# A change to a kernel

A Trainium2 kernel in Tile for eight cores. Each change is traced through the code before it is run; then its result is given, and at the end why.

## The inputs

From the reference program:

~~~python
kernel_name = 'mk_prb_d1_jaxref_r4_0e6463'
~~~

The reference program's inputs, by name, type and shape, before any split over the cores:

~~~text
L0_attn_x: bfloat16 [4, 2048, 256]
L0_attn_Wq: bfloat16 [256, 256]
L0_attn_Wk: bfloat16 [256, 256]
L0_attn_Wv: bfloat16 [256, 256]
L0_attn_Wo: bfloat16 [256, 256]
L0_ffn_w_gate: bfloat16 [704, 256]
L0_ffn_w_up: bfloat16 [704, 256]
L0_ffn_w_down: bfloat16 [256, 704]
~~~

## The kernel

This version passes the check below.

~~~python
import numpy as np
from concourse import mybir
import concourse.bass as bass
F32 = mybir.dt.float32
BF16 = mybir.dt.bfloat16
F16 = mybir.dt.float16
ACT = mybir.ActivationFunctionType
ALU = mybir.AluOpType
AX = mybir.AxisListType
GROUPS = [list(range(8))]
def input_shard_spec():
    ab = ("core_a", "core_b")
    abh = ("core_a", "core_b", "hbm")
    return {
        "L0_attn_x": (ab, None, None),
        "L0_ffn_w_gate": (abh, None),
        "L0_ffn_w_up": (abh, None),
        "L0_ffn_w_down": ("hbm", ab),
    }
def _tables():
    inv = 1.0 / 10000.0 ** (np.arange(8, dtype=np.float64) / 8)
    cos = np.zeros((2, 128, 2048), np.float16)
    sin = np.zeros((2, 128, 2048), np.float16)
    smask = np.zeros((2, 64, 128), np.float32)
    for h in range(2):
        pos = np.zeros(2048)
        for kb in range(16):
            i = np.arange(64)
            pos[kb * 128 : kb * 128 + 64] = 128 * kb + 2 * i + h
            pos[kb * 128 + 64 : kb * 128 + 128] = 128 * kb + 2 * i + 1 - h
        ang = pos[None, :] * inv[:, None]
        for d in range(16):
            sg = -1.0 if d < 8 else 1.0
            for hd in range(8):
                cos[h, hd * 16 + d] = np.cos(ang[d % 8])
                sin[h, hd * 16 + d] = sg * np.sin(ang[d % 8])
        kp = pos[:128]
        qp = pos[:64]
        ok = kp[:, None] <= qp[None, :]
        smask[h] = np.where(ok.T, 0.0, -65000.0)
    return cos, sin, smask
def _banks(qa, qb):
    kbs = [(kb, max(64 * kb, qa), qb) for kb in range(qb // 64)]
    if qa == 0:
        kbs = kbs[1:] + kbs[:1]
    total = sum(q1 - q0 for _, q0, q1 in kbs) // 64
    n = -(-total // 8)
    widths = [64 * (total * (i + 1) // n - total * i // n) for i in range(n)]
    widths.sort()
    out = []
    todo = list(kbs)
    for w in widths:
        row, c = [], 0
        while c < w:
            kb, q0, q1 = todo.pop(0)
            q2 = min(q1, q0 + w - c)
            row.append((kb, c, q0, q2))
            c += q2 - q0
            if q2 < q1:
                todo.insert(0, (kb, q2, q1))
        for r in range(4):
            out.append((w, [(r, *x) for x in row]))
    return out
def _units(banks, sizes):
    units = []
    i = 0
    while i < len(banks):
        n = next(sizes)
        units.append((n, banks[i : i + n]))
        i += n
    return units
def kernel(tc, ins, outs):
    nc = tc.nc
    x = ins["L0_attn_x"]
    out = outs[0]
    V, S, G, T = nc.vector, nc.scalar, nc.gpsimd, nc.tensor
    U16, U32, I32 = mybir.dt.uint16, mybir.dt.uint32, mybir.dt.int32
    cos_np, sin_np, sm_np = _tables()
    import itertools
    import ml_dtypes
    d_cs = nc.inline_tensor(np.stack([cos_np, sin_np], axis=2), "c_cs")
    sm4 = np.concatenate([sm_np.reshape(2, 2, 32, 128).transpose(0, 2, 1, 3)] * 4, axis=1)
    smx = np.concatenate([sm4.reshape(2, 128, 256), np.concatenate([sm_np, sm_np], axis=1)], axis=2)
    d_sm = nc.inline_tensor(smx.astype(np.float16), "c_sm")
    d_idh = nc.inline_tensor(np.eye(128, dtype=np.float16), "c_idh")
    d_idb = nc.inline_tensor(np.eye(128).astype(ml_dtypes.bfloat16), "c_idb")
    blk = np.zeros((128, 8 + 128), np.float32)
    for i in range(128):
        blk[i, i // 16] = 2.86**2 / 256.0
    for i in range(64):
        blk[i, 8 + 32 * (i // 16)] = 2.86**2 / 256.0
    d_blk = nc.inline_tensor(blk, "c_blk")
    pid = nc.sync.partition_id()
    par = nc.sync.snap(pid % 2)
    from contextlib import ExitStack
    with ExitStack() as es:
        pool = lambda name, bufs=1, **k: es.enter_context(tc.sbuf_pool(name=name, bufs=bufs, **k))
        per = pool("per")
        ps_a = es.enter_context(tc.psum_pool(name="ps_a", bufs=1))
        ps_b = es.enter_context(tc.psum_pool(name="ps_b", bufs=1))
        ps_pv = es.enter_context(tc.psum_pool(name="ps_pv", bufs=1))
        ps_m = es.enter_context(tc.psum_pool(name="ps_m", bufs=2))
        tmp = pool("tmp", 2)
        ppool = pool("ppool", 2)
        fpool = pool("fpool", 2)
        load = [0.0]
        def mm(o, w, r, tile_position=None, **k):
            load[0] += r.free_size() * w.partition_size() * min(1.0, max(w.free_size(), 32) / 128) / 128
            if tile_position is not None:
                k["tile_position"] = tile_position
            T.matmul(o, w, r, **k)
        def tr(o, i, d):
            load[0] += i.partition_size() * i.partition_size() / 128
            T.transpose(o, i, d)
        wz = per.tile([128, 512], BF16, name="wz")
        V.memset(wz[:].bitcast(U32), 0)
        one64 = per.tile([128, 64], BF16, name="one64")
        V.memset(one64[:], 1.0)
        def warm(n, ps):
            for _ in range(n):
                mm(ps, wz[:, 0:128], wz[:, 0 : ps.free_size()], start=True, stop=True)
        xs = per.tile([128, 2, 8, 256], BF16, name="xs")
        xv = x[0, :, :].rearrange("(t p two) c -> two p t c", p=128, two=2)
        cs = per.tile([128, 2, 2048], F16, name="cs")
        cosT, sinT = cs[:, 0, :], cs[:, 1, :]
        idh = per.tile([128, 128], F16, name="idh")
        idb = per.tile([128, 128], BF16, name="idb")
        smt = per.tile([128, 3, 128], F16, name="smt")
        sm16 = smt[:, 2, :]
        blkm = per.tile([128, 136], F32, name="blkm")
        wload = {}
        def load_x(t0, n):
            nc.sync.dma_start(out=xs[:, 0, t0 : t0 + n, :], in_=xv[bass.ds(par, 1), :, t0 : t0 + n, :].squeeze(0))
            nc.sync.dma_start(out=xs[:, 1, t0 : t0 + n, :], in_=xv[bass.ds(1 - par, 1), :, t0 : t0 + n, :].squeeze(0))
        def load_w(n, eng):
            w = per.tile([128, 2, 256], BF16, name="w" + n)
            eng.dma_start(out=w[:], in_=ins["L0_attn_W" + n][:, :].rearrange("(m p) c -> p m c", p=128))
            wload[n] = w
        load_x(0, 2)
        nc.scalar.dma_start(out=idb[:], in_=d_idb[:, :])
        load_w("k", nc.scalar)
        load_x(2, 2)
        load_w("q", nc.scalar)
        nc.scalar.dma_start(out=idh[:], in_=d_idh[:, :])
        load_w("v", nc.scalar)
        nc.sync.dma_start(out=cs[:, :, 0:1024], in_=d_cs[bass.ds(par, 1), :, :, 0:1024].squeeze(0))
        nc.sync.dma_start(out=blkm[:], in_=d_blk[:, :])
        nc.sync.dma_start(out=smt[:].rearrange("p a k -> p (a k)"), in_=d_sm[bass.ds(par, 1), :, :].squeeze(0))
        wsh = per.tile([128, 688], BF16, name="wsh")
        G.memset(wsh[:].bitcast(U32), 0)
        hold = []
        def late_loads():
            z = hold[0][0:1, 0:1].bitcast(F32)
            for dst in (wsh[0:1, 0:1], wsh[0:1, 512:513], xs[0:1, 0, 4, 0:1], xs[0:1, 1, 4, 0:1]):
                V.tensor_scalar(dst, z, 0.0, None, ALU.mult)
            load_x(4, 4)
            nc.sync.dma_start(out=wsh[0:88, 0:256], in_=ins["L0_ffn_w_gate"][:, :])
            nc.sync.dma_start(out=wsh[0:88, 256:512], in_=ins["L0_ffn_w_up"][:, :])
            nc.sync.dma_start(out=wsh[:, 512:688], in_=ins["L0_ffn_w_down"][:, :])
            nc.sync.dma_start(out=cs[:, :, 1024:2048], in_=d_cs[bass.ds(par, 1), :, :, 1024:2048].squeeze(0))
            load_w("o", nc.sync)
        Kaug = [per.tile([128, 2048], F16, name=f"Kaug{g}") for g in range(4)]
        Qz = [per.tile([128, 1024], F16, name=f"Qz{g}") for g in range(4)]
        Vt = per.tile([128, 16, 16, 32], BF16, name="Vt")
        ONES16 = 0x3C003C00
        for g in range(2):
            G.memset(Kaug[g][:].bitcast(U32), ONES16)
            G.memset(Qz[g][:].bitcast(U32), 0)
        vt32 = Vt[:].rearrange("p b h d -> p (b h d)").bitcast(U32).rearrange("p (x d) -> p x d", d=16)
        G.memset(vt32[:, 0:128, 8:16], 0x3F803F80)
        for g in range(2, 4):
            G.memset(Kaug[g][:].bitcast(U32), ONES16)
            G.memset(Qz[g][:].bitcast(U32), 0)
        G.memset(vt32[:, 128:256, 8:16], 0x3F803F80)
        wT = {}
        def wtr(n, pp=None):
            pst = (pp or ps_m).tile([128, 2, 256], BF16, name="pst", tag="m" if pp is None else "pv")
            for kc in range(2):
                for m in range(2):
                    tr(pst[:, kc, m * 128 : m * 128 + 128], wload[n][:, m, kc * 128 : kc * 128 + 128], idb[:])
            wt = per.tile([128, 2, 256], BF16, name="wT" + n)
            S.copy(wt[:], pst[:])
            wT[n] = wt[:]
            if n in ("k", "q"):
                wr = per.tile([128, 2, 16, 2, 8], BF16, name="wR" + n)
                pv = pst[:].rearrange("p k (h two d) -> p k h two d", two=2, d=8)
                for a in range(2):
                    S.copy(
                        wr[:, :, :, a, :].rearrange("p k h d -> p (k h) d"),
                        pv[:, :, :, 1 - a, :].rearrange("p k h d -> p (k h) d"),
                    )
                wT[n + "r"] = wr[:].rearrange("p k h two d -> p k (h two d)")
        st = per.tile([128, 2, 8, 6], F32, name="st")
        rstd = per.tile([128, 2, 8], F32, name="rstd")
        nmr = per.tile([128, 2, 8], F32, name="nmr")
        xno = per.tile([128, 8, 256], F16, name="xno")
        xnT = per.tile([128, 2, 2048], F16, name="xnT", tag="xnT_acc")
        def ln_stats(t):
            for o in range(2):
                V.bn_stats(st[:, o, t, :], xs[:, o, t, :])
        def ln_comb(t0, n, fill=()):
            sl = slice(t0, t0 + n)
            f = lambda i: st[:, :, sl, i]
            sm_ = tmp.tile([128, 2, n], F32, name="ln_sm", tag=f"ln_sm{n}")
            dm = tmp.tile([128, 2, n], F32, name="ln_dm", tag=f"ln_dm{n}")
            sv = tmp.tile([128, 2, n], F32, name="ln_sv", tag=f"ln_sv{n}")
            fill = list(fill)
            def gap():
                if fill:
                    fill.pop(0)()
            V.tensor_tensor(dm[:], f(1), f(4), ALU.subtract)
            V.tensor_tensor(sv[:], f(2), f(5), ALU.add)
            V.tensor_tensor(sm_[:], f(1), f(4), ALU.add)
            V.scalar_tensor_tensor(dm[:], dm[:], 0.25, dm[:], ALU.mult, ALU.mult)
            V.tensor_scalar(sv[:], sv[:], 1.0 / 256.0, 1e-5, ALU.mult, ALU.add)
            gap()
            V.tensor_tensor(sv[:], sv[:], dm[:], ALU.add)
            gap()
            r = rstd[:, :, sl]
            V.tensor_scalar(r.bitcast(I32), sv[:].bitcast(I32), -0.5, float(0x5F3759DF), ALU.mult, ALU.add)
            gap()
            for _ in range(2):
                V.tensor_tensor(dm[:], r, r, ALU.mult)
                gap()
                V.scalar_tensor_tensor(dm[:], dm[:], -0.5, sv[:], ALU.mult, ALU.mult)
                gap()
                V.scalar_tensor_tensor(r, dm[:], 1.5, r, ALU.add, ALU.mult)
            V.scalar_tensor_tensor(nmr[:, :, sl], sm_[:], -0.5, r, ALU.mult, ALU.mult)
            for f_ in fill:
                f_()
        def xn_tr(t, eng, act, pp=None):
            ps = (pp or ps_m).tile([128, 2, 2, 2, 64], F16, name="psx", tag="m" if pp is None else "pv")
            for o in range(2):
                if o == 0:
                    xn = xno[:, t, :]
                else:
                    xn = tmp.tile([128, 256], F16, name="xn", bufs=4)[:]
                V.tensor_scalar(xn, xs[:, o, t, :], rstd[:, o, t : t + 1], nmr[:, o, t : t + 1], ALU.mult, ALU.add)
                for kc in range(2):
                    tr(ps[:, kc, :, o, :], xn[:, kc * 128 : kc * 128 + 128], idh[:])
            dst = xnT[:, :, t * 256 : t * 256 + 256]
            src = ps[:].rearrange("p k a o i -> p k (a o i)")
            if act:
                S.copy(dst, src)
            else:
                V.tensor_copy(dst, src)
        KQd = per.tile([128, 2, 3072], F16, name="KQd", tag="KQd_every")
        Kd = [KQd[:, m, 0:2048] for m in range(2)]
        Qd = [KQd[:, m, 2048:3072] for m in range(2)]
        own = lambda ap: ap.rearrange("p (b o i) -> p b o i", o=2, i=64)[:, :, 0, :]
        aqs = {}
        def proj(n, m, c, act, banks=None, late=None):
            t1 = tmp.tile([128, 512], F16, name="rp1")
            t2 = tmp.tile([128, 512], F16, name="rp2")
            if n == "k":
                cc, sn = cosT[:, 512 * c : 512 * c + 512], sinT[:, 512 * c : 512 * c + 512]
                dst = Kd[m][:, 512 * c : 512 * c + 512]
                r = lambda ap: ap
            else:
                cc, sn = own(cosT[:, 1024 * c : 1024 * c + 1024]), own(sinT[:, 1024 * c : 1024 * c + 1024])
                dst = Qd[m][:, 512 * c : 512 * c + 512]
                r = lambda ap: ap.rearrange("p (b i) -> p b i", i=64)
            def half(v):
                w = (wT[n], wT[n + "r"])[v]
                ps = ps_m.tile([128, 512], F32, name="psq", tag="m") if banks is None else banks[v]
                for kc in range(2):
                    if n == "k":
                        rhs = xnT[:, kc, 512 * c : 512 * c + 512]
                    else:
                        rhs = own(xnT[:, kc, 1024 * c : 1024 * c + 1024])
                    mm(ps[:], w[:, kc, 128 * m : 128 * m + 128], rhs, start=kc == 0, stop=kc == 1)
                tt = (t1, t2)[v]
                if v == 1 and act:
                    tb = tmp.tile([128, 512], F16, name="rp3")
                    S.copy(tb[:], ps[:])
                    V.tensor_tensor(r(tt[:]), r(tb[:]), sn, ALU.mult)
                else:
                    V.tensor_tensor(r(tt[:]), r(ps[:]), (cc, sn)[v], ALU.mult)
            half(0)
            yield
            half(1)
            V.tensor_tensor(dst, t1[:], t2[:], ALU.add)
            if n == "q":
                aq = tmp.tile([128, 512], BF16, name="aq")
                if late is not None:
                    S.activation(aq[:], dst, ACT.Square)
                else:
                    V.tensor_tensor(aq[:], dst, dst, ALU.mult)
                aqs[m, c] = aq
            cl = slice(512 * c, 512 * c + 512)
            def spread(gg):
                for r_ in range(4):
                    src = (Kd if n == "k" else Qd)[m][64 * gg + 16 * r_ : 64 * gg + 16 * r_ + 16, cl]
                    dst = (Kaug if n == "k" else Qz)[2 * m + gg][32 * r_ + 1 : 32 * r_ + 17, cl]
                    (nc.gpsimd if r_ % 2 else nc.sync).dma_start(out=dst, in_=src)
            spread(0)
            if late is None:
                spread(1)
            else:
                late.append(lambda: spread(1))
        def set_c(src, m, c0, c1, gs=(0, 1)):
            for gg in gs:
                nc.sync.dma_start(out=Qz[2 * m + gg][0::32, c0:c1], in_=src[4 * gg : 4 * gg + 4, :])
        wc = [None, None]
        kas = {}
        def ksum(m, act):
            ka = tmp.tile([128, 1], F32, name="ka")
            jk = tmp.tile([128, 256], F32, name="jk", bufs=1)
            k0 = Kd[m][:, 0:256]
            if act:
                S.activation(jk[:], k0, ACT.Square, accum_out=ka[:])
            else:
                V.scalar_tensor_tensor(jk[:], k0, 1.0, k0, ALU.mult, ALU.mult, accum_out=ka[:])
            kas[m] = ka
        def cvec(m, c, fast=None):
            if c == 0:
                w = per.tile([128, 136], BF16, name=f"wc{m}")
                V.tensor_scalar(w[:], blkm[:], kas[m][:], None, ALU.mult)
                wc[m] = w[:, 0:8]
                if fast:
                    ps = fast.tile([128, 512], F32, name="pscf", tag="s")
                    mm(ps[:], w[:, 8:136], aqs[m, c][:], start=True, stop=True)
                    rt = tmp.tile([128, 512], I32, name="rtf", tag="rp3f", bufs=1)
                    V.tensor_scalar(rt[:], ps[:].bitcast(I32), 0.5, float((127 << 22) - 2**31), ALU.mult, ALU.add)
                    hold.append(rt)
                    for r in range(4):
                        dst, src = Qz[0][32 * r : 32 * r + 1, 64:512], rt[32 * r : 32 * r + 1, 64:512].bitcast(F32)
                        if r % 2:
                            S.copy(dst, src)
                        else:
                            V.tensor_copy(dst, src)
            aq = aqs[m, c]
            ps = ps_m.tile([128, 4, 8], F32, name="psc", tag="m")
            for qt in range(4):
                mm(ps[:, qt, :], aq[:, 128 * qt : 128 * qt + 128], wc[m], start=True, stop=True)
            rt = tmp.tile([128, 4, 8], I32, name="rt")
            V.tensor_scalar(rt[:], ps[:].bitcast(I32), 0.5, float(127 << 22), ALU.mult, ALU.add)
            c16 = tmp.tile([128, 4, 8], F16, name="c16")
            V.tensor_scalar(c16[:], rt[:].bitcast(F32), -1.0, None, ALU.mult)
            yield
            ps2 = ps_m.tile([8, 512], F16, name="psc2", tag="m")
            for qt in range(4):
                tr(ps2[:, 128 * qt : 128 * qt + 128], c16[:, qt, :], idh[:])
            cr = tmp.tile([8, 512], F16, name="cr")
            V.tensor_copy(cr[:], ps2[:])
            q0 = 64 if c == 0 else 0
            set_c(cr[:, q0:512], m, 512 * c + q0, 512 * c + 512, (1,) if fast else (0, 1))
        def first_max(m):
            cf = tmp.tile([64, 8], F16, name="cf")
            qfs = []
            for gg in range(2):
                qf = tmp.tile([128, 4, 64], F16, name="qf")
                G.memset(qf[:].rearrange("p r q -> p (r q)").bitcast(U32), 0)
                for r in range(4):
                    G.tensor_copy(qf[32 * r : 32 * r + 32, r, :], Qz[2 * m + gg][32 * r : 32 * r + 32, 0:64])
                qfs.append(qf)
            yield
            for gg in range(2):
                ps = ps_m.tile([64, 4, 128], F32, name="psf", tag="m")
                for r in range(4):
                    mm(ps[:, r, :], qfs[gg][:, r, :], Kaug[2 * m + gg][:, 0:128], start=True, stop=True)
                    mm(ps[:, r, :], idh[:, 0:64], sm16, start=False, stop=True, skip_group_check=True)
                V.tensor_reduce(cf[:, 4 * gg : 4 * gg + 4], ps[:], AX.X, ALU.max, negate=True)
                yield
            ps = ps_m.tile([8, 64], F16, name="psft", tag="m")
            tr(ps[:], cf[:], idh[0:64, 0:64])
            cft = tmp.tile([8, 64], F16, name="cft")
            V.tensor_copy(cft[:], ps[:])
            set_c(cft, m, 0, 64)
        def vproj(k2, act, pp=None):
            ps = (pp or ps_m).tile([128, 2, 256], F32, name="psv", tag="m" if pp is None else "pv")
            for a in range(2):
                kb = 2 * k2 + a
                for kc in range(2):
                    mm(
                        ps[:, a, :], xnT[:, kc, kb * 128 : kb * 128 + 128], wT["v"][:, kc, :], start=kc == 0, stop=kc == 1
                    )
            dst = Vt[:, 2 * k2 : 2 * k2 + 2, :, 0:16].rearrange("p b h d -> p (b h) d")
            src = ps[:].rearrange("p b (h d) -> p (b h) d", d=16)
            if act:
                S.copy(dst, src)
            else:
                V.tensor_copy(dst, src)
        O = per.tile([128, 8, 256], BF16, name="O")
        lall = per.tile([128, 4, 8, 4], F32, name="lall")
        def attn_units(tiles):
            sizes = itertools.cycle((3, 2))
            out = []
            for qa, qb in tiles:
                if qb == 64:
                    row = [(256, [(r, 0, 64 * g, 0, 64) for g in range(4)]) for r in range(4)]
                    us = _units(row, sizes)
                    for k, (size, u) in enumerate(us):
                        out.append((qa, qb, -1, size, u, k == 0, k == len(us) - 1))
                    continue
                for g in range(4):
                    us = _units(_banks(qa, qb), sizes)
                    for k, (size, u) in enumerate(us):
                        out.append((qa, qb, g, size, u, k == 0, k == len(us) - 1))
            return out
        def qk(unit):
            qa, qb, g, size, u, _, _ = unit
            n = len(u)
            ps = (ps_a if size == 3 else ps_b).tile([128, size, 512], F32, name="pss", tag="s")
            for level in itertools.zip_longest(*[[(i, *x_) for x_ in segs] for i, (_, segs) in enumerate(u)]):
                level = [x_ for x_ in level if x_]
                for i, r, kb, c0, q0, q1 in level:
                    g_ = g if g >= 0 else c0 // 64
                    mm(
                        ps[:, i, c0 : c0 + q1 - q0],
                        Kaug[g_][32 * r : 32 * r + 32, kb * 128 : kb * 128 + 128],
                        Qz[g_][32 * r : 32 * r + 32, q0:q1],
                        start=True,
                        stop=True,
                    )
                for hh in range(2):
                    for i, r, kb, c0, q0, q1 in level:
                        if q0 == 64 * kb:
                            rows = slice(32 * r, 32 * r + 32)
                            mm(
                                ps[:, i, c0 + 32 * hh : c0 + 32 * hh + 32],
                                smt[rows, hh, :],
                                idh[rows, rows],
                                start=False,
                                stop=True,
                                skip_group_check=True,
                            )
            P = ppool.tile([128, size, 512], BF16, name="P", tag=f"P{size}")
            i = 0
            while i < n:
                k = i
                while k < n and u[k][0] == u[i][0]:
                    k += 1
                S.activation(P[:, i:k, 0 : u[i][0]], ps[:, i:k, 0 : u[i][0]], ACT.Exp, scale=0.25)
                i = k
            return P
        cur = {}
        mark = []
        def pv_mm(*uPs):
            qa, qb, g = uPs[0][0][0:3]
            first, last = uPs[0][0][5], uPs[-1][0][6]
            if first:
                cur["pv"] = ps_pv.tile([128, 512], F32, name="pv", tag="pv")
                cur["seen"] = [0] * 4
                cur["open"] = True
                cur["cover"] = [set() for _ in range(4)]
                cur["n"] = sum(1 for _, b in _banks(qa, qb) for x_ in b if x_[0] == 0) if g >= 0 else 4
            off = qa // 128 * 128
            pv, seen, nseg = cur["pv"], cur["seen"], cur["n"]
            queues = [[] for _ in range(4)]
            for unit, P in uPs:
                for i, (_, segs) in enumerate(unit[4]):
                    for r, *seg in segs:
                        queues[r].append((P, i, *seg))
            busy = [0] * 4
            while any(queues):
                r = min((b, r_) for r_, b in enumerate(busy) if queues[r_])[1]
                P, i, kb, c0, q0, q1 = queues[r].pop(0)
                busy[r] += q1 - q0
                seen[r] += 1
                p0, g_ = (q0 - off, g) if g >= 0 else (c0, c0 // 64)
                cur["cover"][r].update(range(p0 // 64, (p0 + q1 - q0) // 64))
                mm(
                    pv[32 * r : 32 * r + 32, p0 : p0 + q1 - q0],
                    Vt[:, kb, 4 * g_ + r, :],
                    P[:, i, c0 : c0 + q1 - q0],
                    start=seen[r] == 1,
                    stop=seen[r] == nseg,
                    tile_position=(0, 32 * r),
                    skip_group_check=True,
                )
            if last:
                cur["open"] = False
                n = qb - off if g >= 0 else 256
                if qa > off:
                    mm(pv[:, 0:64], idb[:], one64[:], start=False, stop=True, skip_group_check=True)
                U = tmp.tile([128, 512], BF16, name="U")
                V.tensor_copy(U[:, 0:n], pv[:, 0:n])
                return U
        def epilogue(unit, U):
            qa, qb, g = unit[0:3]
            nq = -(-(qb - qa) // 128)
            ut = ps_m.tile([128, 4, 4, 32], BF16, name="ut", tag="m")
            if g < 0:
                for k in range(4):
                    tr(ut[0:64, k, :, :].rearrange("p r d -> p (r d)"), U[:, 64 * k : 64 * k + 64], idb[:])
                rl = tmp.tile([128, 4, 4], F32, name="rl")
                V.tensor_copy(lall[0:64, :, 0, :], ut[0:64, :, :, 16])
                V.reciprocal(rl[0:64], lall[0:64, :, 0, :])
                V.tensor_tensor(
                    O[0:64, 0, :].rearrange("p (g r d) -> p g r d", r=4, d=16),
                    ut[0:64, :, :, 0:16],
                    rl[0:64].unsqueeze(3).broadcast_to([64, 4, 4, 16]),
                    ALU.mult,
                )
                return
            for qt in range(nq):
                tr(ut[:, qt, :, :].rearrange("p r d -> p (r d)"), U[:, qt * 128 : qt * 128 + 128], idb[:])
            qs = slice(qa // 128, qb // 128)
            V.tensor_copy(lall[:, g, qs, :], ut[:, 0:nq, :, 16])
            mark.append(lall[0:1, g, qa // 128, 0:1])
            rl = tmp.tile([128, 4, 4], F32, name="rl")
            V.reciprocal(rl[:, 0:nq, :], lall[:, g, qs, :])
            V.tensor_tensor(
                O[:, qs, 64 * g : 64 * g + 64].rearrange("p q (r d) -> p q r d", d=16),
                ut[:, 0:nq, :, 0:16],
                rl[:, 0:nq, :].unsqueeze(3).broadcast_to([128, nq, 4, 16]),
                ALU.mult,
            )
        b3 = lambda ap: ap.rearrange("p (n k) -> p n k", k=16)
        def scales(src, n, floor, name):
            ab = fpool.tile([128, n], F32, name=name + "ab", tag="qab" + name)
            s = fpool.tile([128, n], F32, name=name + "s", tag="qs" + name)
            iv = fpool.tile([128, n], F32, name=name + "iv", tag="qiv" + name)
            if name != "h" and mark:
                V.tensor_scalar(ab[0:1, 0:1], mark[-1], 0.0, None, ALU.mult)
            V.tensor_reduce(ab[:], b3(src), AX.X, ALU.max, apply_absolute_value=True)
            V.tensor_scalar(s[:], ab[:], 1.0 / 6.0, floor, ALU.mult, ALU.max)
            V.reciprocal(iv[:], s[:])
            return s, iv
        def quant(dst, src, n, floor, post, name):
            bc = lambda ap: ap.unsqueeze(2).broadcast_to([128, n, 16])
            s, iv = scales(src, n, floor, name)
            t = fpool.tile([128, n * 16], BF16, name=name + "t", tag="qt", bufs=3)
            m = fpool.tile([128, n * 16], BF16, name=name + "m", tag="qm", bufs=2)
            V.tensor_tensor(b3(t[:]), b3(src), bc(iv[:]), ALU.mult)
            yield
            V.tensor_scalar(m[:].bitcast(U16), t[:].bitcast(U16), 0x7FFF, None, ALU.bitwise_and)
            V.tensor_scalar(m[:], m[:], 1.0, 68.0, ALU.max, ALU.mult)
            V.tensor_tensor(t[:], t[:], m[:], ALU.add)
            V.tensor_tensor(t[:], t[:], m[:], ALU.subtract)
            if post != 1.0:
                s2 = fpool.tile([128, n], F32, name=name + "s2", tag="qs2" + name)
                V.tensor_scalar(s2[:], s[:], post, None, ALU.mult)
                s = s2
            G.tensor_tensor(b3(dst), b3(t[:]), bc(s[:]), ALU.mult)
        wq = per.tile([128, 688], BF16, name="wq")
        wl = []
        def wgather():
            wall = per.tile([128, 8, 688], BF16, name="wall")
            wl.append(wall)
            yield from quant(wq[:], wsh[:], 43, 1e-12, 1.0, "w")
            with tc.collective(replica_groups=GROUPS, shared_outs=[wall[:]], sems=1) as cc:
                (recv,) = cc.sems
                inc = cc.remote_dma_broadcast_einops(wall[:], wq[:], remote_sem=recv, repeat="R p f -> S p R f")
                cc.wait_inc(recv, inc, acquire=[wall[:]])
        wguT = per.tile([128, 2, 2, 704], BF16, name="wguT")
        wdn = per.tile([128, 2, 704], BF16, name="wdn")
        wdT = per.tile([128, 6, 256], BF16, name="wdT")
        def wtrans_gu(kc, z):
            wall = wl[0]
            ps = ps_m.tile([128, 704], BF16, name="psw", tag="m")
            for R in range(8):
                tr(
                    ps[:, 88 * R : 88 * R + 88],
                    wall[0:88, R, 256 * z + 128 * kc : 256 * z + 128 * kc + 128],
                    idb[0:88, 0:88],
                )
            V.tensor_copy(wguT[:, kc, z, :], ps[:])
        def wdn_load():
            wall = wl[0]
            for hb in range(2):
                nc.sync.dma_start(
                    out=wdn[:, hb, :].rearrange("p (a c) -> p a c", a=4),
                    in_=wall[:].rearrange("p (a h) c -> p h a c", h=2)[:, hb, :, 512:688],
                )
        def wtrans_d(c):
            ps = ps_m.tile([128, 3, 256], BF16, name="psd", tag="m")
            for k in range(3):
                n = 64 if c + k == 5 else 128
                for hb in range(2):
                    tr(
                        ps[0:n, k, 128 * hb : 128 * hb + 128],
                        wdn[:, hb, 128 * (c + k) : 128 * (c + k) + n],
                        idb[:],
                    )
            if c == 0:
                V.tensor_copy(wdT[:, 0:3, :], ps[:])
            else:
                V.tensor_copy(wdT[:, 3:5, :], ps[:, 0:2, :])
                V.tensor_copy(wdT[0:64, 5, :], ps[0:64, 2, :])
        al = []
        xq = per.tile([128, 8, 256], BF16, name="xq")
        def xquant(t2):
            sl = slice(2 * t2, 2 * t2 + 2)
            f = lambda t: t[:, sl, :].rearrange("p t c -> p (t c)")
            return quant(f(xq), f(xno), 32, 1e-12, 1.0, "x")
        xqT = {}
        def ffn_x(t):
            ps = ps_m.tile([128, 2, 2, 128], BF16, name="psxq", tag="m")
            for a in range(2):
                for kc in range(2):
                    tr(ps[:, a, kc, :], xq[:, t + a, kc * 128 : kc * 128 + 128], idb[:])
            xt = fpool.tile([128, 2, 2, 128], BF16, name="xqT")
            V.tensor_copy(xt[:], ps[:])
            xqT[t], xqT[t + 1] = xt[:, 0], xt[:, 1]
        hqs = {}
        def ffn_gu(t):
            hh = fpool.tile([128, 704], F32, name="hh")
            for c0, c1 in ((0, 256), (256, 512), (512, 704)):
                n = c1 - c0
                pg = ps_m.tile([128, 2, 256], F32, name="pg", tag="m")
                for z in range(2):
                    for kc in range(2):
                        mm(
                            pg[:, z, 0:n], xqT[t][:, kc, :], wguT[:, kc, z, c0:c1], start=kc == 0, stop=kc == 1,
                        )
                th = fpool.tile([128, 256], F32, name="th")
                S.activation(th[:, 0:n], pg[:, 0, 0:n], ACT.Tanh, scale=0.5)
                V.scalar_tensor_tensor(hh[:, c0:c1], th[:, 0:n], 1.0, pg[:, 0, 0:n], ALU.add, ALU.mult)
                V.tensor_tensor(hh[:, c0:c1], hh[:, c0:c1], pg[:, 1, 0:n], ALU.mult)
                yield
            hqs[t] = fpool.tile([128, 704], BF16, name="hq")
            yield from quant(hqs[t][:], hh[:], 44, 2e-12, 0.5, "h")
        def ffn_d(t):
            hq = hqs[t]
            ph = ps_m.tile([128, 6, 128], BF16, name="ph", tag="m")
            for c in range(6):
                n = 64 if c == 5 else 128
                tr(ph[0:n, c, :], hq[:, 128 * c : 128 * c + n], idb[:])
            hqT = fpool.tile([128, 6, 128], BF16, name="hqT")
            V.tensor_copy(hqT[:, 0:5, :], ph[:, 0:5, :])
            V.tensor_copy(hqT[0:64, 5, :], ph[0:64, 5, :])
            yield
            pd = ps_m.tile([128, 256], F32, name="pd", tag="m")
            for c in range(6):
                n = 64 if c == 5 else 128
                mm(pd[:], hqT[0:n, c, :], wdT[0:n, c, :], start=c == 0, stop=c == 5)
                if c == 2:
                    yield
            if not al:
                al.append(per.tile([128, 8, 256], F32, name="acc", tag="xnT_acc"))
            V.tensor_tensor(al[0][:, t, :], pd[:], xs[:, 0, t, :], ALU.add)
        def out_proj(t, dst):
            po = ps_m.tile([128, 2, 128], BF16, name="po", tag="m")
            for kc in range(2):
                tr(po[:, kc, :], O[:, t, kc * 128 : kc * 128 + 128], idb[:])
            OT = fpool.tile([128, 2, 128], BF16, name="OT")
            V.tensor_copy(OT[:], po[:])
            yield
            pw = ps_m.tile([128, 256], F32, name="pw", tag="m")
            for kc in range(2):
                mm(pw[:], OT[:, kc, :], wT["o"][:, kc, :], start=kc == 0, stop=kc == 1)
            V.tensor_tensor(dst, pw[:], al[0][:, t, :], ALU.add)
            yield
        def finish(ta, tb):
            nt = tb - ta
            fin = fpool.tile([128, 4, 256], BF16, name="fin", bufs=2)[:, 0:nt, :]
            for t in range(ta, tb):
                yield from out_proj(t, fin[:, t - ta, :])
            if (ta, tb) == (0, 4):
                every = per.tile([128, 8, 4, 256], BF16, name="every", tag="KQd_every")[:, :, 0:nt, :]
            else:
                every = fpool.tile([128, 8, 1, 256], BF16, name="every1")[:]
            with tc.collective(replica_groups=GROUPS, shared_outs=[every], sems=1) as cc:
                (recv,) = cc.sems
                inc = cc.remote_dma_broadcast_einops(
                    every.rearrange("p r q c -> p r (q c)"),
                    fin.rearrange("p q c -> p (q c)"),
                    remote_sem=recv,
                    repeat="R p f -> S p R f",
                )
                cc.wait_inc(recv, inc, acquire=[every])
            ov = out[:, :, :].rearrange("b (t p two) c -> b two p t c", p=128, two=2)
            for t in range(ta, tb):
                for a in range(2):
                    (nc.scalar if a and tb == 8 else nc.sync).dma_start(
                        out=ov[:, a, :, t, :].rearrange("b p c -> p b c"), in_=every[:, a::2, t - ta, 0:256]
                    )
        flags = []
        def check():
            l = lall[:].rearrange("p g q r -> p (g q r)")
            ok = tmp.tile([128, 128], F32, name="ok", bufs=1)
            cnt = tmp.tile([128, 1], F32, name="okc", bufs=1)
            flag = tmp.tile([128, 2], BF16, name="flag", bufs=1)
            V.tensor_scalar(ok[:], l, 1e-32, None, ALU.is_ge)
            V.scalar_tensor_tensor(ok[:], l, 1e35, ok[:], ALU.is_le, ALU.mult, accum_out=cnt[:])
            V.tensor_scalar(flag[:], cnt[:].broadcast_to([128, 2]), 127.5, None, ALU.is_ge)
            return flag
        def verdict():
            ones = tmp.tile([128, 1], BF16, name="ones", bufs=1)
            V.memset(ones[:], 1.0)
            ps = ps_m.tile([1, 8], F32, name="psfl", tag="m")
            mm(ps[:], ones[:], flags[0], start=True, stop=True)
            tot = tmp.tile([1, 1], F32, name="tot", bufs=1)
            toti = tmp.tile([1, 1], I32, name="toti", bufs=1)
            V.tensor_reduce(tot[:], ps[:], AX.X, ALU.add)
            V.tensor_copy(toti[:], tot[:])
            return nc.values_load(toti[:], min_val=0, max_val=1024)
        def true_max(m):
            for qt in range(8):
                cf = tmp.tile([128, 8], F16, name="cft2", bufs=1)
                for h_ in range(8):
                    g, r = 2 * m + h_ // 4, h_ % 4
                    rows = slice(32 * r, 32 * r + 32)
                    mx = tmp.tile([128, 4], F32, name="mx", bufs=1)
                    nk = 256 * (qt + 1)
                    nch = -(-nk // 512)
                    for c in range(nch):
                        k0, k1 = 512 * c, min(nk, 512 * c + 512)
                        ps = ps_m.tile([128, 512], F32, name="pst2", tag="m")
                        mm(
                            ps[:, 0 : k1 - k0], Qz[g][rows, 128 * qt : 128 * qt + 128], Kaug[g][rows, k0:k1],
                            start=True, stop=True,
                        )
                        sc = tmp.tile([128, 512], F32, name="sc2", tag="rp3f", bufs=1)
                        n = k1 - k0
                        V.tensor_copy(sc[:, 0:n], ps[:, 0:n])
                        if c == nch - 1:
                            d = 256 * qt - k0
                            V.tensor_tensor(sc[0:64, d : d + 128], sc[0:64, d : d + 128], sm16[0:64, :], ALU.add)
                            V.memset(sc[0:64, d + 128 : d + 256], -65000.0)
                            V.tensor_tensor(
                                sc[64:128, d + 128 : d + 256], sc[64:128, d + 128 : d + 256], sm16[64:128, :], ALU.add
                            )
                        V.tensor_reduce(mx[:, c : c + 1], sc[:, 0:n], AX.X, ALU.max)
                    V.tensor_reduce(cf[:, h_ : h_ + 1], mx[:, 0:nch], AX.X, ALU.max, negate=True)
                ps = ps_m.tile([8, 128], F16, name="psft2", tag="m")
                tr(ps[:], cf[:], idh[:])
                cft = tmp.tile([8, 128], F16, name="cftt", bufs=1)
                V.tensor_copy(cft[:], ps[:])
                set_c(cft, m, 128 * qt, 128 * qt + 128)
        def fallback():
            for g in range(4):
                for r in range(4):
                    V.memset(Qz[g][32 * r : 32 * r + 1, :], 0.0)
            for m in range(2):
                true_max(m)
            for un in attn_units([(0, 512), (512, 1024)]):
                U = pv_mm((un, qk(un)))
                if U is not None:
                    epilogue(un, U)
            for t in range(8):
                run(finish(t, t + 1))
        def finish_last(flag):
            finw = [fpool.tile([128, 258], BF16, name=f"finw{t}", bufs=1) for t in range(2)]
            every = [fpool.tile([128, 8, 258], BF16, name=f"everyw{t}", bufs=1) for t in range(2)]
            V.tensor_copy(finw[0][:, 256:258], flag[:])
            flags.append(every[0][:, :, 256])
            ov = out[:, :, :].rearrange("b (t p two) c -> b two p t c", p=128, two=2)
            with tc.collective(replica_groups=GROUPS, shared_outs=[every[0][:], every[1][:]], sems=2) as cc:
                incs = []
                for k in range(2):
                    n = 258 - 2 * k
                    for _ in out_proj(6 + k, finw[k][:, 0:256]):
                        pass
                    inc = cc.remote_dma_broadcast_einops(
                        every[k][:, :, 0:n], finw[k][:, 0:n], remote_sem=cc.sems[k], repeat="R p f -> S p R f"
                    )
                    incs.append(inc)
                for k in range(2):
                    cc.wait_inc(cc.sems[k], incs[k], acquire=[every[k][:]])
            for k in range(2):
                for a in range(2):
                    (nc.scalar if a and k else nc.sync).dma_start(
                        out=ov[:, a, :, 6 + k, :].rearrange("b p c -> p b c"), in_=every[k][:, a::2, 0:256]
                    )
        def run(gen):
            for _ in gen or ():
                pass
        def once(f, *a):
            f(*a)
            yield
        def chain(*gens):
            for g_ in gens:
                yield from g_
        def startup():
            psw = ps_b.tile([128, 2, 512], F32, name="psw0", tag="s")
            warm(6, psw[:, 0, :])
            wtr("k")
            wtr("q", ps_pv)
            wtr("v")
            warm(10, psw[:, 1, :])
            for t in range(4):
                ln_stats(t)
            ln_comb(0, 4)
            for t in range(4):
                xn_tr(t, V, True, ps_pv if t % 2 else None)
                if t in (0, 2):
                    warm(1, psw[:, 0, :])
            one = lambda pp, tag: pp.tile([128, 512], F32, name="psp", tag=tag)[:]
            later_ = []
            k0 = proj("k", 0, 0, True, (one(ps_m, "m"), one(ps_a, "s")), later_)
            q0 = proj("q", 0, 0, True, (one(ps_m, "m"), one(ps_pv, "pv")), later_)
            c0 = cvec(0, 0, ps_b)
            with tc.high_priority():
                run(k0)
                ksum(0, True)
                run(q0)
                warm(4, psw[:, 0, :])
                next(c0)
            for f in later_:
                f()
            return c0
        units = attn_units([(64, 512), (512, 768), (0, 64), (768, 1024)])
        first_unit = {}
        for k, un in enumerate(units):
            first_unit.setdefault((un[0], un[2]), k)
        N = len(units)
        tasks = []
        def task(name, gen, cost, deps=(), gap=1, end=N - 3, gaps=(), start=0):
            tasks.append(dict(name=name, gen=gen, cost=list(cost), deps=deps, gap=gap, end=end, last=-99, done=False))
            tasks[-1]["start"] = start
            tasks[-1]["gaps"] = list(gaps) or [gap] * len(tasks[-1]["cost"])
        e = first_unit[64, 1] - 3
        task("v0", once(vproj, 0, True), (0.2,), end=1)
        task("k01", proj("k", 0, 1, True), (0.6, 0.8), end=3)
        task("v1", once(vproj, 1, True), (0.2,), end=4)
        task("c0", startup(), (0.6,), start=1, end=e)
        task("v2", once(vproj, 2, True), (0.2,), end=6)
        task("v3", once(vproj, 3, True), (0.2,), end=6)
        e = first_unit[64, 2] - 4
        task("k10", proj("k", 1, 0, True), (0.6, 0.8), end=e)
        task("ks1", once(ksum, 1, False), (0.3,), ("k10",), end=e)
        task("q10", proj("q", 1, 0, True), (0.6, 0.8), end=e)
        task("c1", cvec(1, 0), (0.4, 0.6), ("ks1", "q10"), 2, gaps=(1, 2), end=e)
        task("k11", proj("k", 1, 1, True), (0.6, 0.8), end=e)
        task("wg", wgather(), (1.3, 1.5), gaps=(1, 5), start=16, end=first_unit[512, 0])
        e = first_unit[512, 0] - 7
        for t in range(4, 8):
            task(f"s{t}", once(ln_stats, t), (0.7,), end=e)
        task("cb", once(ln_comb, 4, 4), (1.1,), ("s7",), end=e)
        for t in range(4, 8):
            task(f"x{t}", once(xn_tr, t, V, True), (0.5,), ("cb",), end=e)
        task("q01", proj("q", 0, 1, True), (0.6, 1.0), ("x7",), end=e)
        task("c01", cvec(0, 1), (0.2, 0.6), ("q01",), 5, end=e)
        e = first_unit[512, 0]
        task("k02", proj("k", 0, 2, True), (0.6, 0.8), ("x5",), end=e)
        task("v4", once(vproj, 4, True), (0.2,), ("x4",), end=e + 3)
        task("v5", once(vproj, 5, True), (0.2,), ("x5",), end=e + 4)
        e = first_unit[512, 2] - 6
        task("k12", proj("k", 1, 2, False), (0.6, 1.0), ("x5",), end=e + 5)
        task("q11", proj("q", 1, 1, False), (0.6, 0.6), ("x7",), end=e)
        task("c11", cvec(1, 1), (0.2, 0.6), ("q11",), 5, end=e)
        e = first_unit[0, -1] - 6
        for m in range(2):
            task(f"fm{m}", first_max(m), (0.0, 0.6, 0.6, 0.2), gaps=(1, 6, 1, 3), start=first_unit[512, 0] + 4 * m, end=e)
        e = first_unit[768, 0]
        task("k03", proj("k", 0, 3, False), (0.6, 0.6), ("x7",), end=e)
        task("k13", proj("k", 1, 3, False), (0.6, 0.6), ("x7",), end=e)
        task("v6", once(vproj, 6, False), (0.6,), ("x6",), end=e)
        task("v7", once(vproj, 7, False), (0.6,), ("x7",), end=e)
        task("wo", once(wtr, "o"), (0.1,))
        for t2 in range(4):
            task(f"xq{t2}", xquant(t2), (0.9, 0.9), gaps=(1, 5), start=first_unit[512, 0])
        for kc in range(2):
            for z in range(2):
                task(f"g{kc}{z}", once(wtrans_gu, kc, z), (0.8,), ("wg",), 12 if kc + z == 0 else 1, start=first_unit[512, 0])
        task("wdl", once(wdn_load), (0.0,), ("g00",))
        task("d0", once(wtrans_d, 0), (0.9,), ("wdl",), 3)
        task("d3", once(wtrans_d, 3), (0.9,), ("wdl",), 3)
        for t in range(8):
            if t % 2 == 0:
                task(f"fx{t}", once(ffn_x, t), (0.6,), (f"xq{t // 2}",), 3)
            task(f"f{t}", ffn_gu(t), (0.8, 0.8, 0.8, 1.2, 1.4), (f"fx{t - t % 2}", "g11"), 1, gaps=(1, 1, 1, 1, 4))
            task(f"h{t}", ffn_d(t), (0.6, 0.2, 0.4), (f"f{t}", "d3"), 5, gaps=(1, 2, 1))
            if t == 4:
                task("fin0", finish(0, 4), (0.4, 0.4) * 4 + (0,), ("h3",), 1)
            if t == 6:
                for t1 in (4, 5):
                    task(f"fin{t1}", finish(t1, t1 + 1), (0.4, 0.4, 0), ("h5",), 2, start=first_unit[768, 0] + 4, end=N - 3)
        def ready(t, k):
            by = {u["name"]: u for u in tasks}
            return not t["done"] and k >= t["start"] and t["last"] + (t["gaps"][0] if t["gaps"] else 1) <= k and all(
                by[d]["done"] and by[d]["last"] + t["gap"] <= k for d in t["deps"] if d in by
            )
        def advance(t, k):
            t["last"] = k
            if t["gaps"]:
                t["gaps"].pop(0)
            if t["cost"]:
                t["cost"].pop(0)
            try:
                next(t["gen"])
            except StopIteration:
                t["done"] = True
                return
            if not t["cost"]:
                run(t["gen"])
                t["done"] = True
        def background(k, budget):
            spent = 0.0
            stepped = True
            while stepped:
                stepped = False
                for t in tasks:
                    if t["done"]:
                        continue
                    late = t["end"] <= k
                    if late or ready(t, k):
                        c = t["cost"][0] if t["cost"] else 0.0
                        if late:
                            deps = [u for u in tasks if u["name"] in t["deps"] and not u["done"]]
                            t2 = deps[0] if deps else t
                            while not t2["done"]:
                                advance(t2, k)
                        elif spent + 0.5 * c < budget:
                            advance(t, k)
                        else:
                            return
                        spent += c
                        stepped = True
                        break
        def need(k):
            best = 0.0
            ends = sorted({t["end"] for t in tasks if not t["done"]})
            for e_ in ends:
                left = sum(sum(t["cost"]) for t in tasks if not t["done"] and t["end"] <= e_)
                best = max(best, left / max(e_ - k, 1))
            return best
        ET = mybir.EngineType
        if True:
            late_loads()
        if True:
            Ps = {}
            load[0] = 0.0
            debt = 512.0
            later = []
            def do_pv(*ks):
                un = units[ks[-1]]
                U = pv_mm(*[(units[k], Ps.pop(k)) for k in ks])
                if U is not None:
                    later.append(lambda: epilogue(un, U))
                return U is not None
            def flush():
                todo = later[:]
                later.clear()
                for f in todo:
                    f()
            for k in range(0, N + 3, 2):
                deferred = None
                for t in [t for t in tasks if not t["done"] and t["end"] <= k]:
                    background(k, 0.0)
                    break
                if k < N:
                    Ps[k] = qk(units[k])
                flush()
                if 0 <= k - 3 and k - 2 < N and units[k - 3][0:3] == units[k - 2][0:3]:
                    do_pv(k - 3, k - 2)
                elif 0 <= k - 3 < N:
                    ended = do_pv(k - 3)
                    if ended:
                        deferred = k - 2
                if deferred is None and k - 2 in Ps and k - 2 >= 0:
                    do_pv(k - 2)
                if k + 1 < N:
                    Ps[k + 1] = qk(units[k + 1])
                if deferred is not None and deferred < N:
                    do_pv(deferred)
                if k < N:
                    rate = need(k)
                    background(k, rate)
                    flush()
                    background(k + 1, rate)
                    bank_ns = sum(b[0] / 1.2 for u in units[k : k + 2] for b in u[4])
                    debt = min(max(debt + 1.35 * bank_ns - load[0], -400.0), 2048.0)
                    load[0] = 0.0
                    run_ = []
                    if cur.get("open"):
                        done = [b for b in range(8) if all(b in cv for cv in cur["cover"])]
                        runs = [[b for b in done if a <= b and all(x_ in done for x_ in range(a, b))] for a in done]
                        run_ = max(runs, key=len, default=[])[:4]
                    if len(run_) > 1:
                        cl = slice(64 * run_[0], 64 * run_[-1] + 64)
                        for _ in range(max(0, min(6, int(debt // (64 * len(run_)))))):
                            mm(
                                cur["pv"][:, cl], wz[:, 0:128], wz[:, 0 : 64 * len(run_)], start=False, stop=False,
                                skip_group_check=True,
                            )
                    elif N - 40 < k < N - 2 and debt >= 512:
                        warm(min(3, int(debt // 512)), ps_m.tile([128, 512], F32, name="psw1", tag="m")[:])
            flush()
            for t in tasks:
                if not t["done"]:
                    run(t["gen"])
            flag = check()
            finish_last(flag)
            passed = verdict()
            with tc.If(passed < 1024):
                fallback()
~~~

## The check

Each version is built for the chip and then run in the instruction-level simulator with its race detector on. The run must end, and the outputs must be finite and agree with the reference within bounds. A version can fail by a data race, a semaphore race, a deadlock, NaN or inf, wrong values, a read of memory that it has not written, or a refusal by the build. The simulator fills memory that was never written with NaN and refuses most reads of bytes that still belong to an earlier tile. Tile gives a tile its slot at its first write; tiles of one tag take their slots in the order in which the code first writes them, while other ready work may be reordered; a deadlock over slots is found when the kernel is built.

## Change 1, to the kernel above

~~~diff
--- before.py
+++ after.py
@@ -398,9 +398,19 @@
                     for k, (size, u) in enumerate(us):
                         out.append((qa, qb, g, size, u, k == 0, k == len(us) - 1))
             return out
+        cur = {}
+        def covered():
+            if not cur.get("open"):
+                return []
+            done = [b for b in range(8) if all(b in cv for cv in cur["cover"])]
+            runs = [[b for b in done if a <= b and all(x_ in done for x_ in range(a, b))] for a in done]
+            return max(runs, key=len, default=[])[:4]
         def qk(unit):
             qa, qb, g, size, u, _, _ = unit
             n = len(u)
+            run_ = covered()
+            idle = [r for r in range(4) if r not in [segs[0][0] for _, segs in u]]
+            fill = 2 if idle and len(run_) > 1 else 0
             ps = (ps_a if size == 3 else ps_b).tile([128, size, 512], F32, name="pss", tag="s")
             for level in itertools.zip_longest(*[[(i, *x_) for x_ in segs] for i, (_, segs) in enumerate(u)]):
                 level = [x_ for x_ in level if x_]
@@ -412,6 +422,14 @@
                         Qz[g_][32 * r : 32 * r + 32, q0:q1],
                         start=True,
                         stop=True,
+                    )
+                if fill:
+                    fill -= 1
+                    rows = slice(32 * idle[0], 32 * idle[0] + 32)
+                    cols = 64 * len(run_)
+                    mm(
+                        cur["pv"][:, 64 * run_[0] : 64 * run_[0] + cols], wz[rows, 0:128], wz[rows, 0:cols],
+                        start=False, stop=False, skip_group_check=True,
                     )
                 for hh in range(2):
                     for i, r, kb, c0, q0, q1 in level:
@@ -434,7 +452,6 @@
                 S.activation(P[:, i:k, 0 : u[i][0]], ps[:, i:k, 0 : u[i][0]], ACT.Exp, scale=0.25)
                 i = k
             return P
-        cur = {}
         mark = []
         def pv_mm(*uPs):
             qa, qb, g = uPs[0][0][0:3]
@@ -953,13 +970,9 @@
                     flush()
                     background(k + 1, rate)
                     bank_ns = sum(b[0] / 1.2 for u in units[k : k + 2] for b in u[4])
-                    debt = min(max(debt + 1.35 * bank_ns - load[0], -400.0), 2048.0)
+                    debt = min(max(debt + 1.45 * bank_ns - load[0], -400.0), 2048.0)
                     load[0] = 0.0
-                    run_ = []
-                    if cur.get("open"):
-                        done = [b for b in range(8) if all(b in cv for cv in cur["cover"])]
-                        runs = [[b for b in done if a <= b and all(x_ in done for x_ in range(a, b))] for a in done]
-                        run_ = max(runs, key=len, default=[])[:4]
+                    run_ = covered()
                     if len(run_) > 1:
                         cl = slice(64 * run_[0], 64 * run_[-1] + 64)
                         for _ in range(max(0, min(6, int(debt // (64 * len(run_)))))):
@@ -967,8 +980,6 @@
                                 cur["pv"][:, cl], wz[:, 0:128], wz[:, 0 : 64 * len(run_)], start=False, stop=False,
                                 skip_group_check=True,
                             )
-                    elif N - 40 < k < N - 2 and debt >= 512:
-                        warm(min(3, int(debt // 512)), ps_m.tile([128, 512], F32, name="psw1", tag="m")[:])
             flush()
             for t in tasks:
                 if not t["done"]:
~~~

### Trace

1. Hunks in order.
 - `cur = {}` moves above `qk`, and a helper `covered()` is made from the old loop code. It reads `cur["open"]` and `cur["cover"]`.
 - `qk` computes `run_`, `idle` and `fill` before it creates its `ps` tile (ps_a, 3 banks, or ps_b, 2 banks, tag `s`).
 - After the score matmuls of a level, up to two new matmuls write `cur["pv"]` (ps_pv, one bank, tag `pv`) from `wz[rows, 0:128]` and `wz[rows, 0:cols]`.
 - The old `cur = {}` after `qk` is deleted.
 - The debt factor goes from 1.35 to 1.45, and `run_` comes from `covered()`.
 - The `elif ... warm(...)` branch, which took a ps_m tile `psw1`, is removed.

2. Names. `pv_mm`, `qk` and `covered` all close over one dict. The first `qk(units[0])` finds no `"open"`, so `cur.get("open")` is None and the result is `[]`; `cur["pv"]` is not touched. `pv_mm` sets pv, seen, open and cover in the same call, so an open state always has a cover list. `run_` is read once per `qk`, and no `pv_mm` runs inside `qk`, so it stays valid. `wz` is zeroed in full by `V.memset(wz[:].bitcast(U32), 0)` before any use, and nothing rewrites it.

3. Operand legality. `rows` is 32 partitions at 0, 32, 64 or 96, and both operands start there. The stationary is 32x128 and the moving operand 32x`cols`, with `cols` at most 4*64 = 256. The output is 128 partitions of fp32, at most 1 KiB inside one 2 KiB bank. The score matmul has the same form: `Kaug[g_][32 * r : 32 * r + 32, ...]` with 128 columns. `w.partition_size()` in `mm` gives 32. These operands are legal.

4. Which row tile is idle? `_banks` emits r = 0,1,2,3 per width, and `_units` cuts 3, 2, 3, 2. From a group that starts with size 3: unit [0,1,2] has idle 3; [3,0] has idle[0] = 1; [1,2,3] has 0; [0,1] has 2; [2,3,0] has 1; [1,2] has 0; [3,0,1] has 2; [2,3] has 0. All segments of a bank share r, so `segs[0][0]` speaks for the bank. In the tile (0, 64) a bank's four segments also share r. The mask matmuls use `rows` of r, so the idle strip is free for the whole unit.

5. Does the filler change sums? The operands are zero, so where the written-bit is set it adds 0. Where a bit were clear it would write zeros, which matters only if that column later expected a first write or old data. `covered()` lists only 64-column blocks that all four r have written, so bits are set on all four quadrants. Can a later `start=True` clear them? `start=seen[r] == 1` fires once per quadrant, and a block in all four covers means each r has already passed its first matmul. For the group (64, 512), block 0 is never in cover, so the filler starts at column 64 or later. The closing `mm(pv[:, 0:64], idb[:], one64[:], start=False, ...)` still finds clear bits there. For (768, 1024), off = 768, so blocks are 0 to 3, inside the written columns. The sums stay as they were.

6. Lifetime of pv. When the last unit is folded in, `cur["open"] = False` precedes the copy to U, so no later `qk` names that tile. At k = 0, `qk(0)` and `qk(1)` have no filler. At k = 2, `qk(2)` has none, `do_pv(0)` opens group 0, and `qk(3)` may fill if two adjacent blocks are covered by all r. Where a group's last unit is `k-3`, `do_pv(k-3)` closes, `qk(k+1)` sees `[]`, and the deferred `do_pv(k-2)` opens the next tile. On the last trips `k < N` fails and no `qk` is made. The final unit is `last`, so `fallback()` starts closed, and inside it the tile is one that the fallback itself created. No stale access is found.

7. PSUM conflicts between engines: only VectorE's copy to U reads pv, after the group's last matmul, and Tile orders it against TensorE. The score matmuls and the Exp reads are in other banks.

8. TensorE against itself: could fillers on two different row tiles meet in the pv bank? The Trainium skill's PSUM page says different row tiles may not access one bank at the same time, and that software must order them. Within one unit both fillers use `idle[0]`, one row tile. Between `qk(k)` and `qk(k+1)` a `do_pv` lies whenever pv stays open; its matmuls have P and Vt on 128 partitions, so they occupy every row group and share rows with both fillers.

9. The other gap is `qk(k+1)` to `qk(k+2)`, which may hold no `do_pv`. There the main loop issues `wz[:, 0:128]` fillers of 128 rows into pv under the same `run_` condition, when debt is at least 64*len(run_), at most 256. Five banks of about 448 columns give about 1867 ns, times 1.45 about 2700, against about 1120 of load for scores and pv. Debt therefore usually suffices. If it does not, background matmuls, nearly all on full rows, were issued in that same gap. Also, by step 4, the next unit always uses the earlier idle row: 3 is in [3,0], 1 in [1,2,3], 0 in [0,1], 2 in [2,3,0], 1 in [1,2], 0 in [3,0,1], 2 in [2,3], 0 in [0,1,2]. Its score matmul on that row precedes the new filler and must follow the old filler in the same strip. The skill's TensorE page says matmuls start and complete in program order. The overlap is thus closed in practice, though this last argument is weaker than a full-row matmul between.

10. Order under reordering: all pv writers touch one tile, so their program order on the TensorE queue is kept. The filler needs no new slot and waits only on earlier pv writers and `wz`, so no slot cycle arises.

11. Removed branch: `psw1` was never read. Its removal takes away one ps_m turn and no wait that protects another tile; ps_m users get their releases from their own readers. The 1.45 factor only changes the count of zero fillers, still capped at 6.

12. Weighing: the riskiest new access is the 32-row filler into the pv bank beside full-row and other row-tile writers. It is closed by `do_pv` and the full-row fillers between units, and by the `seen[r] == 1` start rule for values. A detector that pairs row tiles strictly could still object to the gap in step 9. The forecast is a pass.

Verdict before the run: it passes the check (chance of passing: 77 in 100).

### Result

The version failed with a data race.

~~~text
concourse.bass_interp.WorkerRaceCondition: Worker process crashed during simulation: 1 (exit code 1), 2 (exit code 1), 3 (exit code 1), 4 (exit code 1), 5 (exit code 1), 6 (exit code 1), 7 (exit code 1), 8 (exit code 1)
Worker 1 raised bass_rust.PsumBankConflict: PSUM bank conflict (core 0): PE WRITE(pv_420) and the earlier PE WRITE(pv_420) both use PSUM bank 5, partitions 0-31, and nothing orders them: the earlier instruction is PE instruction #294 and engine PE is only synchronized with PE instructions through #286. PSUM collision: two Tensor Engine matmuls from different row tiles (stationary operands at SBUF partitions 0 and 64, tiling mode 32x128) write the same PSUM bank quadrant (partitions 0-127 and 0-127) without ordering. The PE array runs different row tiles of one tiling mode concurrently; on trn2 [cut]
Prior Instruction I-501 :  PE Matmult out=[dt.float32@pv_420_set+64:[[512, 128], [1, 256]]] in=[dt.bfloat16@wz_120_set:[[512, 32], [1, 256]], dt.bfloat16@wz_120_set:[[512, 32], [1, 128]]] start_tensor_calc=False stop_tensor_calc=False tile_size=(32, 128) tile_position=(0, 0) ldweights=False  layer=timed_kernel
Current Instruction I-536 :  PE Matmult out=[dt.float32@pv_420_set+64:[[512, 128], [1, 256]]] in=[dt.bfloat16@wz_120_set+32768:[[512, 32], [1, 256]], dt.bfloat16@wz_120_set+32768:[[512, 32], [1, 128]]] start_tensor_calc=False stop_tensor_calc=False tile_size=(32, 128) tile_position=(64, 0) ldweights=False  layer=timed_kernel
Prior Instruction Traceback:
File "kernel.py", line 964, in kernel
Ps[k + 1] = qk(units[k + 1])
File "kernel.py", line 430, in qk
mm(
File "kernel.py", line 111, in mm
T.matmul(o, w, r, **k)
~~~

## Trying a fix

The message pairs two fillers in `pv_420`, PSUM bank 5: prior I-501 (PE #294) from `wz` at partition 0 and current I-536 at partition 64, both in mode 32x128. PE was only synchronized through #286. The rest of the mode sentence and the current traceback are cut. Recounting `_units`, [1, 2] gives `idle[0]` = 0 and the next unit, [3, 0, 1], gives 2; that is likely the pair. `idle[0]` therefore moves between units while one `pv` tile stays open. Steps 8 and 9 relied on intervening full-row matmuls and a shared score strip, but queue order does not protect different row tiles in one bank. The repair chosen here is to keep every 32-row `pv` writer on one row tile. Restricting `idle` to strip 3 covers both fillers of a unit and all later units.

~~~diff
--- before.py
+++ after.py
@@ -410,5 +410,5 @@
             n = len(u)
             run_ = covered()
-            idle = [r for r in range(4) if r not in [segs[0][0] for _, segs in u]]
+            idle = [r for r in (3,) if r not in [segs[0][0] for _, segs in u]]
             fill = 2 if idle and len(run_) > 1 else 0
             ps = (ps_a if size == 3 else ps_b).tile([128, size, 512], F32, name="pss", tag="s")
~~~

Every 32-row filler now has its operands at partition 96, so no two write `pv` from different row tiles. Units that use strip 3 add none. The other writers of that bank have 128-row operands, a different mode, and the filler at #294 was accepted among them. No tile or slot is added, and zeros still reach only covered blocks. The remaining risk is a hidden conflict between tiling modes or a fault later in the run. Chance of passing: 84 in 100.

The patched version passed the check.

The run confirms that narrow fillers confined to one row tile pass; which two units clashed stays an inference, and the patched version was not run on a chip. The patch cures the fault without adding order. It gives up fillers in every unit that uses strip 3: five of the eight in a group such as the first. While the first group's `pv` is open, `qk(5)` to `qk(10)` could fill before; only `qk(5)` and `qk(8)` still do. The code shows no other narrow writer of `pv`.

## Why change 1 failed

The message and the Trainium skill's PSUM page give the rule: different row tiles must not write one PSUM bank at the same time, and software has to order them. Before the change, the fillers in `pv` used all rows, `wz[:, 0:128]`, so no narrow row tile wrote it. A run on a chip can fail too: that page measures error 1004 at four or more fp32 columns. Whether this pair would overlap there is not run.

The trace in hindsight. Step 9 went wrong. It found the right gap, and its list even holds the likely transition, "0 in [3,0,1]", but closed it with "Debt therefore usually suffices" and with in-order completion. "Usually" is no ordering, and its load of 1120 left out background matmuls. Its fallback on those matmuls is no ordering either; besides, `background(k, rate)` may advance no task and ready work may be reordered. The page that step 8 cited asks software to synchronize row tiles, and queue order is not that synchronization. That a later score matmul shares the earlier strip was assumed to order a filler on another strip.

Step 8 also leaned on shared rows, for gaps that hold a `do_pv`; neither run tests that argument, since the patched version has one narrow row tile only. The program order that step 10 finds kept for one tile is real, but it does not keep two row tiles apart.

Step 12 repeated the closure of step 9 and was wrong with it, though its caution about a strict detector was right. The condition that step 6 sets for `qk(3)` is not met, because unit 0 leaves r = 3 uncovered. The first filler comes from `qk(5)`, after `do_pv(1, 2)` has completed the cover of blocks 1 to 7, of which `covered()` returns the first four.

To carry over. When matmuls on fewer than 128 rows are added to write a shared PSUM bank quadrant, list the row tile and tiling mode of each writer; two different row tiles of one tiling mode need an explicit ordering or separate PSUM tiles, because queue order on TensorE does not provide it.
